# A change to a kernel

A Trainium2 kernel in raw Bass. Each change is traced through the code before it is run; then its result is given, and at the end why.

## The inputs

From the reference program:

~~~python
kernel_name = 'mk_seq_postln_d1_jaxref_r2_486bb3'
~~~

The reference program's inputs, by name, type and shape:

~~~text
L0_attn_x: float32 [8, 1024, 512]
L0_attn_W_in: float32 [512, 2048]
L0_attn_b_in: float32 [2048]
L0_attn_conv_w: float32 [1024, 1, 4]
L0_attn_conv_b: float32 [1024]
L0_attn_A: float32 [1024, 16]
L0_attn_C: float32 [1024, 16]
L0_attn_Dp: float32 [1024]
L0_attn_W_out: float32 [1024, 512]
L0_attn_b_out: float32 [512]
L0_ffn_ln_gamma: float32 [512]
L0_ffn_ln_beta: float32 [512]
L0_ffn_fc1_q: int32 [512, 2048]
L0_ffn_fc1_scales: float32 [4, 2048]
L0_ffn_fc1_bias: float32 [2048]
L0_ffn_fc2_q: int32 [2048, 512]
L0_ffn_fc2_scales: float32 [16, 512]
L0_ffn_fc2_bias: float32 [512]
~~~

## The kernel

This version passes the check below. Parts that the changes do not touch are left out, as marked.

~~~python
from contextlib import ExitStack
import concourse.bass as bass
from concourse import mybir
F32 = mybir.dt.float32
F16 = mybir.dt.float16
I32 = mybir.dt.int32
ALU = mybir.AluOpType
ACT = mybir.ActivationFunctionType
P = 128
B, L, D = 8, 1024, 512
E, NS, KC = 1024, 16, 4
F, G = 2048, 128
T = 64
TOK = B * T
CHUNKS = L // T
TT = TOK // P
KD, KE, KF = D // P, E // P, F // P
PAD = KC - 1
W_SCALE = 64.0
C_SCALE = 16.0
GATE_SCALE = 2.0 * C_SCALE
EPS = 1e-5
COL_BIN = 0
COL_CW = COL_BIN + 2 * KE
COL_CB = COL_CW + KE * KC
COL_DP = COL_CB + KE
COL_GAM = COL_DP + KE
COL_BET = COL_GAM + KD
# ... lines 29 to 31 left out
NPAR = COL_S2 + KF * KD
LAG = 2
STEPS = KF + LAG
ACT_K = KF // 2
SEL_W = 2 * P - NS
STEP_U = 6
STEP_SEL = 8
STEP_CHAIN = 9
CHAIN_PER = 6
STEP_R2 = 0
STEP_OUT = 5
STEP_X1B = 11
STEP_XB = 16
STEP_PREP = 15
R_LOOP = (4, CHUNKS - 1)
def chain_in_a(s):
    if s < STEP_CHAIN:
        return 0, 0
    return (s - STEP_CHAIN) * CHAIN_PER, (s - STEP_CHAIN + 1) * CHAIN_PER
CHAIN_B = (STEPS - STEP_CHAIN) * CHAIN_PER
def on_dve(k, m):
    return m < 2 or (m == 2 and k >= ACT_K)
def n_zdve(k, m):
    return 2 * k + max(0, k - ACT_K) + m + 1
def n_zact(k, m):
    return 2 * k + (m - 2) + 1 if k < ACT_K else 2 * ACT_K + (k - ACT_K) + 1
def n_zadd(k, m):
    return n_zact(k, m) - 2
N_ZDVE, N_ZACT, N_ZADD = n_zdve(KF - 1, 2), n_zact(KF - 1, 3), n_zadd(KF - 1, 3)
def seq_block_kernel(nc, xT_d, x_d, win_d, wout_d, q1_d, q2_d, par_d, bout_d, b2_d, a_d, ct_d,
                     selu_d, selh_d, ident_d, out_d):
    ctx = ExitStack()
    with ctx:
        def sb(name, shape, dt):
            return ctx.enter_context(nc.sbuf_tensor(name, shape, dt))
        def sem(name):
            return ctx.enter_context(nc.semaphore(name))
        win = sb("win", [P, 2, KD, 2 * E], F16)
        wout = sb("wout", [P, 2, KE, D], F16)
        q1 = sb("q1", [P, KD, F], F16)
        q2 = sb("q2", [P, KF, D], F16)
# ... lines 73 to 80 left out
        bout = sb("bout", [P, D], F32)
        b2h = sb("b2h", [P, D], F32)
        neg_half = sb("neg_half", [P, TT], F32)
        xT_raw = sb("xT_raw", [P, KD, TOK], F32)
        xT = sb("xT", [P, 2, KD, TOK], F16)
        xp = sb("xp", [P, KE, B, PAD + T], F32)
        xc = sb("xc", [P, KE, B, T], F32)
        conv_acc = sb("conv_acc", [P, 2, B, T], F32)
        u_part = conv_acc[:, 0, :, :].rearrange("p b t -> p (b t)")
        u_sb = sb("u_sb", [P, T], F32)
        h_sb = sb("h_sb", [P, 1 + T], F32)
        h_hi = sb("h_hi", [P, T], F16)
# ... lines 93 to 111 left out
        acc_bank = [ctx.enter_context(nc.psum_tensor(f"acc{n}", [P, 512], F32)) for n in range(4)]
        work = [ctx.enter_context(nc.psum_tensor(f"work{n}", [P, 512], F32)) for n in range(4)]
        FC1_BANK, FC2_BANK, MISC, ZBANK = (0, 1, 2, 0), (1, 2, 0, 1), 2, 3
        s_par = sem("params_loaded")
        s_const = sem("consts_loaded")
        s_stage = [sem(f"stage_loaded{n}") for n in range(2)]
        s_wconv_hi = sem("weights_hi_part")
        s_wconv = sem("weights_converted")
        s_wq = sem("ffn_converted")
        s_setup = sem("setup_done")
        s_pool0 = sem("pool_setup")
        s_ct = sem("ct_step")
        s_xraw = sem("xT_loaded")
        s_xhi = sem("xT_hi")
        s_xlo = sem("xT_lo_dve")
        s_xlo2 = sem("xT_lo_pool")
        s_xres_in = sem("x_loaded")
        s_xb = sem("x_plus_bias")
        s_xp_ps = sem("xp_psum")
        s_xp = sem("xp_ready")
        s_conv = sem("conv_step")
# ... lines 133 to 135 left out
        s_U_ps = sem("u_psum")
# ... lines 137 to 142 left out
        s_z_ps = sem("z_psum")
# ... lines 144 to 178 left out
        stage = [x1b[:, :, :].rearrange("p a b -> p (a b)"), ffn_tmp[:, :, :].rearrange("p a b -> p (a b)")]
        ct_raw = zT[0:3 * NS, 0:2, :].rearrange("p a b -> p (a b)")
        def wait(eng, s, chunk, per, n):
            v = chunk * per + n
            if isinstance(v, int) and v <= 0:
                return
            eng.wait_ge(s, v)
        def col(c):
            return par[:, c:c + 1]
        def heads(ap):
            return ap.rearrange("p (b t) -> p b t", b=B)
        def prep_m(r):
            return 2 * r if not isinstance(r, int) or r < CHUNKS else 2 * r - 1
        def prep_f(r):
            return 2 * r - 1 if not isinstance(r, int) or r > 0 else 0
        class Round:
            def __init__(self, r):
                known = isinstance(r, int)
                self.r, self.f, self.m, self.b, self.d = r, r, r - 1, r - 2, r - 3
                self.has_f, self.has_m, self.has_b, self.has_d = (
                    not known or 0 <= r - n < CHUNKS for n in range(4))
                self.has_next = not known or r + 1 < CHUNKS
        def rounds(eng, body):
            for r in range(R_LOOP[0]):
                body(Round(r))
            with eng.Fori(*R_LOOP) as r:
                body(Round(r))
            for r in range(R_LOOP[1], CHUNKS + 3):
                body(Round(r))
        PIECES = [("win_x", 0), ("win_x", 1), ("win_z", 0), ("win_z", 1), ("wout", 0), ("wout", 1)] \
            + [("q1", g) for g in range(4)] + [("q2", g) for g in range(4)]
        N_FLOAT = 6
        def stage_src(kind, n):
            if kind == "win_x":
                return win_d[:, 2 * n:2 * n + 2, 0:E]
# ... lines 214 to 220 left out
        block = ctx.enter_context(nc.Block())
        @block.sync
        def _(sp):
            def load_xT(c):
                sp.dma_start(xT_raw[:, :, :], xT_d[c]).then_inc(s_xraw, 16)
            def load_piece(n):
                kind, k = PIECES[n]
                if n >= N_FLOAT + 2:
                    sp.wait_ge(s_wq, n - 2 - N_FLOAT + 1)
                elif n >= 2:
                    sp.wait_ge(s_wconv, n - 2 + 1)
                dst = stage[n % 2]
                if n >= N_FLOAT:
                    dst = dst.bitcast(I32)
                src = stage_src(kind, k)
                if kind != "q1":
                    dst = dst.rearrange("p (a b) -> p a b", a=src.shape[1])
                sp.dma_start(dst, src).then_inc(s_stage[n % 2], 16)
            def raw_used(q):
                wait(sp, s_xhi, q, 4, 4)
                wait(sp, s_xlo, q, 2, 2)
                wait(sp, s_xlo2, q, 2, 2)
            sp.dma_start(par[:, :], par_d).then_inc(s_par, 16)
            load_piece(0)
            load_xT(0)
            load_piece(1)
            for dst, src in ((a_sb[:, :, :], a_d), (selu[:, :], selu_d), (selh[:, :, :, :], selh_d),
                             (ct_raw, ct_d), (ident[:, :], ident_d), (bout[:, :], bout_d), (b2h[:, :], b2_d)):
                sp.dma_start(dst, src).then_inc(s_const, 16)
            for n in range(2, N_FLOAT):
                load_piece(n)
            def body(R):
                if R.has_m:
                    raw_used(prep_f(R.r) if R.has_f else prep_m(R.r - 1))
                    load_xT(R.m)
                if R.has_next:
                    raw_used(prep_m(R.r) if R.has_m else prep_f(R.r))
                    load_xT(R.r + 1)
                if not R.has_m and R.has_f:
                    for n in range(N_FLOAT, len(PIECES)):
                        load_piece(n)
                if R.has_d:
                    wait(sp, s_on, R.d, 4, 4)
                    sp.dma_start(out_d[R.d], x1b[:, :, :]).then_inc(s_out, 16)
                if R.has_m:
                    wait(sp, s_x1b, R.b, 4, 4)
                    sp.dma_start(xr[:, :, :], x_d[R.m]).then_inc(s_xres_in, 16)
            rounds(sp, body)
            sp.wait_ge(s_out, 16 * CHUNKS)
        @block.scalar
        def _(act):
            def x_hi(q, k):
                if k == 0:
                    wait(act, s_xraw, q, 16, 16)
                nc.scalar.activation(xT[:, 0, k, :], xT_raw[:, k, :], ACT.Copy).then_inc(s_xhi, 1)
            def xp_evac(c, e):
                wait(act, s_xp_ps, c, 8, e + 1)
                wait(act, s_xc, c - 1, 8, e + 1)
                nc.scalar.activation(xp[:, e, :, PAD:PAD + T], heads(work[(ZBANK, 0)[e % 2]][:, :]), ACT.Identity,
                                     bias=col(COL_BIN + e), scale=1.0 / W_SCALE).then_inc(s_xp, 1)
            def xc_copy(c, e):
                wait(act, s_conv, c, 5 * KE, 10 * (e // 2) + 9 + e % 2)
                wait(act, s_v, c - 1, 8, e + 1)
                nc.scalar.activation(xc[:, e, :, :], xp[:, e, :, PAD:PAD + T], ACT.Copy).then_inc(s_xc, 1)
            def ln_apply(c, n, t, dst, src, done):
                wait(act, s_nm[n], c, 1, 1)
                nc.scalar.activation(dst[:, t, :], src[:, t, :], ACT.Identity, bias=nmr[:, n, t:t + 1],
                                     scale=rstd[:, n, t:t + 1]).then_inc(done, 1)
# ... lines 289 to 347 left out
            def h3_evac(c):
                wait(act, s_h_ps, c, 1, 1)
                wait(act, s_c_ps, c - 1, 8, 8)
                nc.scalar.activation(h3[:, :], work[MISC][0:3 * NS, :], ACT.Copy).then_inc(s_h3, 1)
            def gate_tanh(c, e):
                wait(act, s_z_ps, c, 8, e + 1)
                wait(act, s_y, c, 8, e)
                nc.scalar.activation(gth[:, :], work[ZBANK][:, :], ACT.Tanh,
                                     bias=bz_half[:, e:e + 1], scale=0.5 / W_SCALE).then_inc(s_th, 1)
            def body(R):
                if R.has_m:
                    for t in range(CHAIN_B, T):
                        h_step(R.m, t)
                for e in range(KE):
                    if R.has_f:
                        xp_evac(R.f, e)
                    if R.has_b and e == 1:
                        for t in range(TT):
                            ln_apply(R.b, 0, t, xr, xr, s_x1)
                    if R.has_b and e == 4:
                        for t in range(TT):
                            if t == 0:
                                wait(act, s_flo, R.d, KF, KF)
                            ln_apply(R.b, 1, t, nrm, xr, s_n)
                    if R.has_m and e == 4:
                        h3_evac(R.m)
                    if R.has_b and e == 5:
                        for k in range(KD):
                            nT_evac(R.b, k)
                if R.has_m:
                    if R.has_f:
                        wait(act, s_xp_ps, R.f, 8, 8)
                    else:
                        wait(act, s_z_ps, R.m - 1, 8, 8)
                    for k in range(KD):
                        x_hi(prep_m(R.r), k)
                for s in range(STEPS):
                    if R.has_b and s < KF:
                        fc1_first(R.b, s)
                    if R.has_f and s == STEP_U + 1:
                        u_part_evac(R.f)
                    if R.has_f and s == STEP_SEL + 1:
                        carry(R.f)
                        u_evac(R.f)
                    a, z = chain_in_a(s) if R.has_f else (0, 0)
                    if R.has_b and 1 <= s <= KF:
                        silu(R.b, s - 1)
                    for t in range(a, z):
                        h_step(R.f, t)
                    if R.has_b and s >= LAG:
                        for m in range(2, KD):
                            if not on_dve(s - LAG, m):
                                fc2_read(R.b, s - LAG, m)
                    if R.has_m and (s == 0 or (s % 2 == 1 and s < 2 * KE - 1)):
                        gate_tanh(R.m, (s + 1) // 2)
                    if R.has_f and s % 2 == 0 and 2 <= s:
                        xc_copy(R.f, s // 2 - 1)
                    if R.has_d and s == STEP_OUT:
                        for t in range(TT):
                            ln_apply(R.d, 2, t, x1b, x1b, s_on)
                    if R.has_next and s == STEP_PREP:
                        if R.has_m:
                            wait(act, s_z_ps, R.m, 8, 8)
                        else:
                            wait(act, s_xp_ps, R.f, 8, 8)
                        for k in range(KD):
                            x_hi(prep_f(R.r + 1), k)
            nc.scalar.preload_act_table_set("silu_and_others")
            for k in range(KD):
                x_hi(0, k)
            act.wait_ge(s_par, 16)
            act.wait_ge(s_setup, 4)
            rounds(act, body)
        @block.vector
        def _(dve):
            def setup():
                dve.wait_ge(s_par, 16)
                nc.vector.tensor_scalar(bz_half[:, :], par[:, COL_BIN + KE:COL_BIN + 2 * KE], 0.5, None,
                                        ALU.mult).then_inc(s_setup, 1)
                nc.vector.memset(xp[:, :, :, 0:PAD], 0.0).then_inc(s_setup, 1)
                nc.vector.memset(h_sb[:, T:T + 1], 0.0).then_inc(s_setup, 1)
                nc.vector.tensor_scalar(dp_sc[:, :], par[:, COL_DP:COL_DP + KE], C_SCALE, None,
                                        ALU.mult).then_inc(s_setup, 1)
            def setup_ct():
                dve.wait_ge(s_const, 16 * 7)
                nc.vector.tensor_scalar(ct3[:, :], ct_raw, C_SCALE, None, ALU.mult).then_inc(s_ct, 1)
                dve.wait_ge(s_ct, 1)
                lo = slice(2 * NS, 3 * NS)
                nc.vector.scalar_tensor_tensor(ct3[lo, :], ct_raw[lo, :], C_SCALE, ct3[lo, :],
                                               ALU.mult, ALU.subtract).then_inc(s_ct, 1)
            def split_piece(n):
                kind, k = PIECES[n]
                dve.wait_ge(s_stage[n % 2], 16 * (n // 2 + 1))
                if kind == "wout":
                    hi, lo = (wout[:, q, 4 * k:4 * k + 4, :] for q in range(2))
                    raw = stage[n % 2].rearrange("p (a b) -> p a b", a=4)
                else:
                    at = 0 if kind == "win_x" else E
                    hi, lo = (win[:, q, 2 * k:2 * k + 2, at:at + E] for q in range(2))
                    raw = stage[n % 2].rearrange("p (a b) -> p a b", a=2)
                nc.vector.tensor_scalar(hi, raw, W_SCALE, None, ALU.mult).then_inc(s_wconv_hi, 1)
                dve.wait_ge(s_wconv_hi, n + 1)
                nc.vector.scalar_tensor_tensor(lo, raw, W_SCALE, hi, ALU.mult, ALU.subtract)\
                    .then_inc(s_wconv, 1)
            def x_lo(q, k):
                wait(dve, s_xhi, q, 4, k + 1)
                nc.vector.tensor_tensor(xT[:, 1, k, :], xT_raw[:, k, :], xT[:, 0, k, :], ALU.subtract)\
                    .then_inc(s_xlo, 1)
            def conv_step(c, pair, j):
                per, at = 5 * KE, 10 * pair
                for i in range(2):
                    e = 2 * pair + i
                    x, acc = xp[:, e], conv_acc[:, i]
                    if j == 0:
                        wait(dve, s_xp, c, 8, e + 1)
                        if pair > 0:
                            wait(dve, s_conv, c, per, at - 1 + i)
                        else:
                            wait(dve, s_U_ps, c - 1, 1, 1)
                        nc.vector.tensor_scalar(acc, x[:, :, 0:T], col(COL_CW + KC * e), col(COL_CB + e),
                                                ALU.mult, ALU.add).then_inc(s_conv, 1)
                        continue
                    wait(dve, s_conv, c, per, at + 2 * j - 1 + i)
                    if j < KC - 1:
                        nc.vector.scalar_tensor_tensor(acc, x[:, :, j:j + T], col(COL_CW + KC * e + j), acc,
                                                       ALU.mult, ALU.add).then_inc(s_conv, 1)
                    elif j == KC - 1:
                        nc.vector.tensor_copy(x[:, :, 0:PAD], x[:, :, T:T + PAD]).then_inc(s_conv, 1)
                    else:
                        nc.vector.scalar_tensor_tensor(x[:, :, PAD:PAD + T], x[:, :, PAD:PAD + T],
                                                       col(COL_CW + KC * e + PAD), acc,
                                                       ALU.mult, ALU.add).then_inc(s_conv, 1)
            def ln_stats(c, n, src, src_sem, t):
                wait(dve, src_sem, c, 4, t + 1)
                nc.vector.bn_stats(stats[:, n, t, :], src[:, t, :]).then_inc(s_st[n], 1)
            def ln_finish(c, n):
                for t in range(TT):
                    dve.wait_ge(s_setup, 4)
                    wait(dve, s_st[n], c, 4, t + 1)
                    nc.vector.bn_aggr(mv[:, n, t, :], stats[:, n, t, :]).then_inc(s_mv[n], 1)
                wait(dve, s_mv[n], c, 4, 4)
                nc.vector.tensor_scalar(veps[:, n, :], mv[:, n, :, 1], EPS, None, ALU.add).then_inc(s_ve[n], 1)
            def ln_shift(c, n):
                wait(dve, s_rs[n], c, 1, 1)
                nc.vector.scalar_tensor_tensor(nmr[:, n, :], mv[:, n, :, 0], -1.0, rstd[:, n, :],
                                               ALU.mult, ALU.mult).then_inc(s_nm[n], 1)
# ... lines 494 to 498 left out
            def residual2(c, t):
                wait(dve, s_zt_ps, c, 4, t + 1)
                wait(dve, s_x1b, c, 4, t + 1)
                nc.vector.scalar_tensor_tensor(x1b[:, t, :], acc_bank[t][:, :], 0.5,
                                               x1b[:, t, :], ALU.mult, ALU.add).then_inc(s_r2, 1)
            def nT_lo(c, k):
                wait(dve, s_nt, c, 4, k + 1)
                nc.vector.tensor_tensor(nT[:, 1, k, :], tmp[:, k % 2, :], nT[:, 0, k, :], ALU.subtract)\
                    .then_inc(s_nlo, 1)
# ... lines 508 to 531 left out
            def h_parts(c):
                wait(dve, s_h, c, T + 1, T + 1)
                wait(dve, s_h_ps, c - 1, 1, 1)
                nc.vector.tensor_copy(h_hi[:, :], h_sb[:, 1:T + 1]).then_inc(s_hhi, 1)
                wait(dve, s_hhi, c, 1, 1)
                nc.vector.tensor_tensor(h_lo[:, :], h_sb[:, 1:T + 1], h_hi[:, :], ALU.subtract).then_inc(s_hlo, 1)
# ... lines 538 to 544 left out
            def gate(c, e):
# ... lines 546 to 554 left out
                else:
                    wait(dve, s_ok, c - 1, KE - 1, KE - 2 + e)
                nc.vector.tensor_copy(y_ring[:, e % 3, 0, :], gy[:, :]).then_inc(s_yhi, 1)
            def body(R):
                if R.has_b:
                    for t in range(TT):
                        residual(R.b, t)
                        ln_stats(R.b, 0, xr, s_r, t)
                    ln_finish(R.b, 0)
                if R.has_m:
                    h_parts(R.m)
                if R.has_b:
                    ln_shift(R.b, 0)
                if R.has_f:
                    for j in range(5):
                        conv_step(R.f, 0, j)
                if R.has_b:
                    for t in range(TT):
                        ln_stats(R.b, 1, xr, s_x1, t)
                    ln_finish(R.b, 1)
                    ln_shift(R.b, 1)
                if R.has_f:
                    for j in range(5):
                        conv_step(R.f, 1, j)
                if R.has_b:
                    for k in range(KD):
                        nT_lo(R.b, k)
                if R.has_m:
                    for k in (0, 2):
                        x_lo(prep_m(R.r), k)
                for s in range(STEPS):
                    if R.has_m and (s == 1 or (s % 2 == 0 and 2 <= s < 2 * KE)):
                        gate_v(R.m, s // 2)
                    if R.has_b and s < KF:
                        fc1_groups(R.b, s)
                    if R.has_f and s < 5:
                        conv_step(R.f, 2 + 2 * s // 5, 2 * s % 5)
                    if R.has_b and s >= LAG:
                        for m in range(3):
                            if on_dve(s - LAG, m):
                                fc2_add(R.b, s - LAG, m)
                    if R.has_m and (s == 1 or (s % 2 == 0 and 2 <= s < 2 * KE)):
                        gate(R.m, s // 2)
                    if R.has_f and s < 5:
                        conv_step(R.f, 2 + (2 * s + 1) // 5, (2 * s + 1) % 5)
                    if R.has_d and STEP_R2 <= s < STEP_R2 + TT:
                        residual2(R.d, s - STEP_R2)
                        ln_stats(R.d, 2, x1b, s_r2, s - STEP_R2)
                        if s == STEP_R2 + TT - 1:
                            ln_finish(R.d, 2)
                    if R.has_d and s == STEP_R2 + TT:
                        ln_shift(R.d, 2)
                    if R.has_next and s == STEP_PREP + 1:
                        for k in (0, 2):
                            x_lo(prep_f(R.r + 1), k)
            setup()
            for n in range(2):
                split_piece(n)
            for k in (0, 2):
                x_lo(0, k)
            for n in range(2, N_FLOAT):
                split_piece(n)
            setup_ct()
            rounds(dve, body)
        @block.gpsimd
        def _(pool):
            def x_lo(q, k):
                wait(pool, s_xhi, q, 4, k + 1)
                nc.gpsimd.tensor_tensor(xT[:, 1, k, :], xT_raw[:, k, :], xT[:, 0, k, :], ALU.subtract)\
                    .then_inc(s_xlo2, 1)
            def x_bias(c, t):
                wait(pool, s_xres_in, c, 16, 16)
                nc.gpsimd.tensor_tensor(xr[:, t, :], xr[:, t, :], bout[:, :], ALU.add).then_inc(s_xb, 1)
            def ln_rstd(c, n):
                wait(pool, s_ve[n], c, 1, 1)
                nc.gpsimd.tensor_tensor(rstd[:, n, :], veps[:, n, :], neg_half[:, :], ALU.pow)\
                    .then_inc(s_rs[n], 1)
            def x1_bias(c, t):
                wait(pool, s_x1, c, 4, t + 1)
                wait(pool, s_out, c - 1, 16, 16)
                nc.gpsimd.tensor_tensor(x1b[:, t, :], xr[:, t, :], b2h[:, :], ALU.add).then_inc(s_x1b, 1)
            def silu_lo(c, s):
                wait(pool, s_fhi, c, KF, s + 1)
                nc.gpsimd.tensor_tensor(f_ring[:, s % 3, 1, :], fs[:, s % 2, :], f_ring[:, s % 3, 0, :],
                                        ALU.subtract).then_inc(s_flo, 1)
            def fc2_add(c, k, m):
                wait(pool, s_za, c, N_ZACT, n_zact(k, m))
                if k >= 2:
                    wait(pool, s_zp, c, N_ZADD, n_zadd(k - 1, m))
                nc.gpsimd.tensor_tensor(zT[:, m, :], zT[:, m, :], tmp[:, m - 2, :], ALU.add).then_inc(s_zp, 1)
            def y_lo(c, e):
                wait(pool, s_yhi, c, 8, e + 1)
                nc.gpsimd.tensor_tensor(y_ring[:, e % 3, 1, :], gy[:, :], y_ring[:, e % 3, 0, :],
                                        ALU.subtract).then_inc(s_ylo, 1)
            def body(R):
                if R.has_b:
                    ln_rstd(R.b, 0)
                    ln_rstd(R.b, 1)
                if R.has_m:
                    for k in (1, 3):
                        x_lo(prep_m(R.r), k)
                if R.has_f and not R.has_m:
                    for n in range(N_FLOAT, len(PIECES)):
                        kind, g = PIECES[n]
                        pool.wait_ge(s_stage[n % 2], 16 * (n // 2 + 1))
                        raw = stage[n % 2].bitcast(I32)
                        dst = q1[:, g, :]
                        if kind == "q2":
                            raw, dst = raw.rearrange("p (a b) -> p a b", a=4), q2[:, 4 * g:4 * g + 4, :]
                        nc.gpsimd.tensor_scalar(dst, raw, -128.0, 1.0, ALU.add, ALU.mult).then_inc(s_wq, 1)
                for s in range(STEPS):
                    if R.has_b and 1 <= s <= KF:
                        silu_lo(R.b, s - 1)
                    if R.has_m and (s == 1 or (s % 2 == 0 and 2 <= s < 2 * KE)):
                        y_lo(R.m, s // 2)
                    if R.has_b and s > LAG:
                        for m in range(2, KD):
                            if not on_dve(s - LAG, m):
                                fc2_add(R.b, s - LAG, m)
                    if R.has_d and s == STEP_R2 + TT - 1:
                        ln_rstd(R.d, 2)
                    if R.has_b and STEP_X1B <= s < STEP_X1B + TT:
                        x1_bias(R.b, s - STEP_X1B)
                    if R.has_m and s >= STEP_XB:
                        for t in (2 * (s - STEP_XB), 2 * (s - STEP_XB) + 1):
                            x_bias(R.m, t)
                    if R.has_next and s == STEP_PREP + 1:
                        for k in (1, 3):
                            x_lo(prep_f(R.r + 1), k)
            nc.gpsimd.memset(neg_half[:, :], -0.5).then_inc(s_pool0, 1)
            for k in (1, 3):
                x_lo(0, k)
            pool.wait_ge(s_const, 16 * 7)
            nc.gpsimd.tensor_scalar(b2h[:, :], b2h[:, :], 0.5, 0.0, ALU.mult, ALU.add).then_inc(s_pool0, 1)
            pool.wait_ge(s_pool0, 2)
            rounds(pool, body)
        @block.tensor
        def _(pe):
            def three(out, lhs_hi, lhs_lo, rhs_hi, rhs_lo, start, stop):
                nc.tensor.matmul(out, lhs_hi, rhs_hi, start=start, stop=False)
                nc.tensor.matmul(out, lhs_hi, rhs_lo, start=False, stop=False)
                return nc.tensor.matmul(out, lhs_lo, rhs_hi, start=False, stop=stop)
            def xT_ready(q, k):
                wait(pe, s_xhi, q, 4, k + 1)
                if k % 2 == 0:
                    wait(pe, s_xlo, q, 2, k // 2 + 1)
                else:
                    wait(pe, s_xlo2, q, 2, k // 2 + 1)
            def in_proj(out, e, k):
                w = slice(e * P, (e + 1) * P)
                return three(out, win[:, 0, k, w], win[:, 1, k, w], xT[:, 0, k, :], xT[:, 1, k, :],
                             k == 0, k == KD - 1)
            def x_proj(R, e):
                if e >= 2:
                    wait(pe, s_xp, R.f, 8, e - 1)
                elif e == 0:
                    wait(pe, s_th, R.b, 8, 8)
                elif R.has_d:
                    wait(pe, s_zd, R.d, N_ZDVE, N_ZDVE)
                for k in range(KD):
                    if e == 0:
                        xT_ready(prep_f(R.r), k)
                    mm = in_proj(work[(ZBANK, 0)[e % 2]][:, :], e, k)
                mm.then_inc(s_xp_ps, 1)
            def turn_back(R, t):
                wait(pe, s_zd, R.d, N_ZDVE, N_ZDVE)
                wait(pe, s_zp, R.d, N_ZADD, N_ZADD)
                if R.has_b:
                    wait(pe, s_r, R.b, 4, t + 1)
                else:
                    wait(pe, s_r2, R.d - 1, 4, 4)
                for k in range(KD):
                    mm = nc.tensor.transpose(acc_bank[t][:, k * P:(k + 1) * P], zT[:, k, t * P:(t + 1) * P],
                                             ident[:, :])
                mm.then_inc(s_zt_ps, 1)
            def norm_T(R, k):
                if k == 0:
                    wait(pe, s_n, R.b, 4, 4)
                    if R.has_d:
                        wait(pe, s_za, R.d, N_ZACT, N_ZACT)
                elif k == 1:
                    if R.has_m:
                        wait(pe, s_h3, R.m, 1, 1)
                    else:
                        wait(pe, s_v, R.b, 8, 8)
                        wait(pe, s_zd, R.d, N_ZDVE, N_ZDVE)
                else:
                    wait(pe, s_nt, R.b, 4, k - 1)
                for t in range(TT):
                    mm = nc.tensor.transpose(work[1 + k % 2][:, t * P:(t + 1) * P], nrm[:, t, k * P:(k + 1) * P],
                                             ident[:, :])
                mm.then_inc(s_nt_ps, 1)
# ... lines 747 to 836 left out
            def h_select(R):
# ... lines 838 to 843 left out
                for b in range(B):
# ... lines 845 to 847 left out
                    mm = nc.tensor.matmul(o, selh[:, 1, b, :], h_lo[:, :], start=False, stop=b == B - 1,
                                          skip_group_check=True)
                mm.then_inc(s_h_ps, 1)
            def z_proj(R, e, k):
                if k == 0:
# ... lines 853 to 855 left out
                        wait(pe, s_xp, R.f, 8, 7)
                    else:
                        wait(pe, s_th, R.b, 8, 8)
                if e == 0:
                    xT_ready(prep_m(R.r), k)
                mm = in_proj(work[ZBANK][:, :], KE + e, k)
                if k == KD - 1:
                    mm.then_inc(s_z_ps, 1)
            def ch_proj(R, e):
                if e == 0:
# ... lines 866 to 874 left out
            def out_proj(R, k, t):
# ... lines 876 to 887 left out
                if k == KE - 1:
                    mm.then_inc(s_o_ps, 1)
                elif t == TT - 1:
                    mm.then_inc(s_ok, 1)
            def body(R):
                for e in range(KE):
                    if R.has_f:
                        x_proj(R, e)
                    if R.has_m and e == 3:
                        h_select(R)
                    if R.has_b and e == 5:
                        for k in range(KD):
                            norm_T(R, k)
                    if R.has_d and e == 6:
                        for t in range(TT):
                            turn_back(R, t)
                for i in range(2):
                    products(R, 0, i)
                if R.has_m:
                    for k in range(KD):
                        z_proj(R, 0, k)
                    ch_proj(R, 0)
                for e in range(1, KE + 1):
                    for i in range(4):
                        if R.has_m and e < KE:
                            z_proj(R, e, i)
                        products(R, 2 * e - 1, i)
                    if R.has_m and e < KE:
                        ch_proj(R, e)
                    for i in range(4):
                        if R.has_m and e >= 2:
                            out_proj(R, e - 2, i)
                        products(R, 2 * e, i)
                    if R.has_f and 2 * e == STEP_U:
                        u_proj(R)
                    if R.has_f and 2 * e == STEP_SEL:
                        u_select(R)
                for i in range(4):
                    if R.has_m:
                        out_proj(R, KE - 1, i)
                    products(R, STEPS - 1, i)
            pe.wait_ge(s_wconv, 2)
            pe.wait_ge(s_const, 16 * 7)
            body(Round(0))
            pe.wait_ge(s_wconv, N_FLOAT)
            pe.wait_ge(s_ct, 2)
            pe.wait_ge(s_wq, len(PIECES) - N_FLOAT)
            for r in range(1, R_LOOP[0]):
                body(Round(r))
            with pe.Fori(*R_LOOP) as r:
                body(Round(r))
            for r in range(R_LOOP[1], CHUNKS + 3):
                body(Round(r))
def kernel(**inputs):
# ... lines 942 to 951 left out
    A = v["L0_attn_A"]
# ... lines 953 to 985 left out
    for name, a in arrays.items():
        a = np.ascontiguousarray(a)
        feed[f"{name}_dram"] = a
        args.append(nc.dram_tensor(f"{name}_dram", a.shape, mybir.dt.from_np(a.dtype), kind="ExternalInput").ap())
    args.append(nc.dram_tensor("out_dram", (CHUNKS, P, TT, D), F32, kind="ExternalOutput").ap())
# ... lines 991 to 995 left out
~~~

## The check

Each version is built for the chip and then run in the instruction-level simulator with its race detector on. The run must end, and the outputs must be finite and agree with the reference within bounds. A version can fail by a data race, a semaphore race, a deadlock, NaN or inf, wrong values, a read of memory that it has not written, or a refusal by the build. The simulator fills memory that was never written with NaN and refuses most reads of bytes that still belong to an earlier tile. The race detector takes semaphore waits and drains, with what follows from them, as order. Queue order serves between TensorE's matmuls and transposes, except in the row-tile case below; on another engine it does not order a compute instruction's write after an earlier compute instruction's read, whatever the distance. It also counts as data races, when nothing orders them, two engines on one PSUM bank and 32-partition quadrant, reads included; two matmuls from different row tiles of one tiling mode into one bank and quadrant; and two Pool instructions in which different Q7 cores both read or both write the same 16 partitions, the cores being counted from each operand's start partition. A wait on an engine's compute instruction covers its earlier compute instructions. Most reads of SBUF or PSUM bytes last written under another tensor's name are refused, padding included.

## Change 1, to the kernel above

~~~diff
--- before.py
+++ after.py
@@ -34,21 +34,27 @@
 STEPS = KF + LAG
 ACT_K = KF // 2
 SEL_W = 2 * P - NS
-STEP_U = 6
-STEP_SEL = 8
-STEP_CHAIN = 9
-CHAIN_PER = 6
+CONV_B = 13
+CONV_A = {0: 2, 1: 1, 3: 1, 5: 2, 7: 1}
+STEP_U = 8
+STEP_SEL = 10
+STEP_CHAIN = 11
+CHAIN_PER = 8
 STEP_R2 = 0
 STEP_OUT = 5
-STEP_X1B = 11
-STEP_XB = 16
-STEP_PREP = 15
-R_LOOP = (4, CHUNKS - 1)
+STEP_X1B = 7
+STEP_XB = 13
+STEP_PREP = 14
+STEP_PREP2 = 16
+R_LOOP = (4, CHUNKS - 2)
 def chain_in_a(s):
     if s < STEP_CHAIN:
         return 0, 0
-    return (s - STEP_CHAIN) * CHAIN_PER, (s - STEP_CHAIN + 1) * CHAIN_PER
-CHAIN_B = (STEPS - STEP_CHAIN) * CHAIN_PER
+    return min(T, (s - STEP_CHAIN) * CHAIN_PER), min(T, (s - STEP_CHAIN + 1) * CHAIN_PER)
+CHAIN_B = min(T, (STEPS - STEP_CHAIN) * CHAIN_PER)
+def conv_in_a(s):
+    a = CONV_B + sum(CONV_A.get(q, 0) for q in range(s))
+    return [divmod(n, 5) for n in range(a, a + CONV_A.get(s, 0))]
 def on_dve(k, m):
     return m < 2 or (m == 2 and k >= ACT_K)
 def n_zdve(k, m):
@@ -81,11 +87,11 @@
         bout = sb("bout", [P, D], F32)
         b2h = sb("b2h", [P, D], F32)
         neg_half = sb("neg_half", [P, TT], F32)
-        xT_raw = sb("xT_raw", [P, KD, TOK], F32)
-        xT = sb("xT", [P, 2, KD, TOK], F16)
+        xT_ring = sb("xT_ring", [P, 2, 2, KD, TOK], F16)
         xp = sb("xp", [P, KE, B, PAD + T], F32)
         xc = sb("xc", [P, KE, B, T], F32)
         conv_acc = sb("conv_acc", [P, 2, B, T], F32)
+        xT_raw = conv_acc[:, :, :, :].rearrange("p a b t -> p a (b t)")
         u_part = conv_acc[:, 0, :, :].rearrange("p b t -> p (b t)")
         u_sb = sb("u_sb", [P, T], F32)
         h_sb = sb("h_sb", [P, 1 + T], F32)
@@ -123,8 +129,7 @@
         s_ct = sem("ct_step")
         s_xraw = sem("xT_loaded")
         s_xhi = sem("xT_hi")
-        s_xlo = sem("xT_lo_dve")
-        s_xlo2 = sem("xT_lo_pool")
+        s_xlo = sem("xT_lo")
         s_xres_in = sem("x_loaded")
         s_xb = sem("x_plus_bias")
         s_xp_ps = sem("xp_psum")
@@ -187,13 +192,12 @@
             return par[:, c:c + 1]
         def heads(ap):
             return ap.rearrange("p (b t) -> p b t", b=B)
-        def prep_m(r):
-            return 2 * r if not isinstance(r, int) or r < CHUNKS else 2 * r - 1
-        def prep_f(r):
-            return 2 * r - 1 if not isinstance(r, int) or r > 0 else 0
         class Round:
-            def __init__(self, r):
+            def __init__(self, r, odd=None):
                 known = isinstance(r, int)
+                odd = r % 2 if known else odd
+                self.first, self.second = known and r == 0, known and r == 1
+                self.slot_f, self.slot_m = odd, 1 - odd
                 self.r, self.f, self.m, self.b, self.d = r, r, r - 1, r - 2, r - 3
                 self.has_f, self.has_m, self.has_b, self.has_d = (
                     not known or 0 <= r - n < CHUNKS for n in range(4))
@@ -201,8 +205,9 @@
         def rounds(eng, body):
             for r in range(R_LOOP[0]):
                 body(Round(r))
-            with eng.Fori(*R_LOOP) as r:
-                body(Round(r))
+            with eng.Fori(*R_LOOP, 2) as r:
+                body(Round(r, 0))
+                body(Round(r + 1, 1))
             for r in range(R_LOOP[1], CHUNKS + 3):
                 body(Round(r))
         PIECES = [("win_x", 0), ("win_x", 1), ("win_z", 0), ("win_z", 1), ("wout", 0), ("wout", 1)] \
@@ -221,8 +226,13 @@
         block = ctx.enter_context(nc.Block())
         @block.sync
         def _(sp):
-            def load_xT(c):
-                sp.dma_start(xT_raw[:, :, :], xT_d[c]).then_inc(s_xraw, 16)
+            def load_xT(c, half):
+                if half == 0:
+                    wait(sp, s_U_ps, c - 1, 1, 1)
+                else:
+                    wait(sp, s_xhi, c, 4, 2)
+                    wait(sp, s_xlo, c, 4, 2)
+                sp.dma_start(xT_raw, xT_d[c][:, 2 * half:2 * half + 2, :]).then_inc(s_xraw, 16)
             def load_piece(n):
                 kind, k = PIECES[n]
                 if n >= N_FLOAT + 2:
@@ -236,43 +246,40 @@
                 if kind != "q1":
                     dst = dst.rearrange("p (a b) -> p a b", a=src.shape[1])
                 sp.dma_start(dst, src).then_inc(s_stage[n % 2], 16)
-            def raw_used(q):
-                wait(sp, s_xhi, q, 4, 4)
-                wait(sp, s_xlo, q, 2, 2)
-                wait(sp, s_xlo2, q, 2, 2)
             sp.dma_start(par[:, :], par_d).then_inc(s_par, 16)
+            load_xT(0, 0)
             load_piece(0)
-            load_xT(0)
+            load_xT(0, 1)
             load_piece(1)
             for dst, src in ((a_sb[:, :, :], a_d), (selu[:, :], selu_d), (selh[:, :, :, :], selh_d),
                              (ct_raw, ct_d), (ident[:, :], ident_d), (bout[:, :], bout_d), (b2h[:, :], b2_d)):
                 sp.dma_start(dst, src).then_inc(s_const, 16)
-            for n in range(2, N_FLOAT):
-                load_piece(n)
             def body(R):
-                if R.has_m:
-                    raw_used(prep_f(R.r) if R.has_f else prep_m(R.r - 1))
-                    load_xT(R.m)
-                if R.has_next:
-                    raw_used(prep_m(R.r) if R.has_m else prep_f(R.r))
-                    load_xT(R.r + 1)
-                if not R.has_m and R.has_f:
+                if R.first:
+                    for n in range(2, N_FLOAT):
+                        load_piece(n)
+                if R.second:
                     for n in range(N_FLOAT, len(PIECES)):
                         load_piece(n)
                 if R.has_d:
                     wait(sp, s_on, R.d, 4, 4)
                     sp.dma_start(out_d[R.d], x1b[:, :, :]).then_inc(s_out, 16)
+                if R.has_next:
+                    load_xT(R.r + 1, 0)
                 if R.has_m:
                     wait(sp, s_x1b, R.b, 4, 4)
                     sp.dma_start(xr[:, :, :], x_d[R.m]).then_inc(s_xres_in, 16)
+                if R.has_next:
+                    load_xT(R.r + 1, 1)
             rounds(sp, body)
             sp.wait_ge(s_out, 16 * CHUNKS)
         @block.scalar
         def _(act):
-            def x_hi(q, k):
-                if k == 0:
-                    wait(act, s_xraw, q, 16, 16)
-                nc.scalar.activation(xT[:, 0, k, :], xT_raw[:, k, :], ACT.Copy).then_inc(s_xhi, 1)
+            def x_hi(c, slot, k):
+                if k % 2 == 0:
+                    wait(act, s_xraw, c, 32, 16 * (k // 2 + 1))
+                    wait(act, s_z_ps, c - 2, 8, 8)
+                nc.scalar.activation(xT_ring[:, slot, 0, k, :], xT_raw[:, k % 2, :], ACT.Copy).then_inc(s_xhi, 1)
             def xp_evac(c, e):
                 wait(act, s_xp_ps, c, 8, e + 1)
                 wait(act, s_xc, c - 1, 8, e + 1)
@@ -361,26 +368,19 @@
                 for e in range(KE):
                     if R.has_f:
                         xp_evac(R.f, e)
-                    if R.has_b and e == 1:
+                    if R.has_b and e == 2:
                         for t in range(TT):
                             ln_apply(R.b, 0, t, xr, xr, s_x1)
-                    if R.has_b and e == 4:
+                    if R.has_m and e == 3:
+                        h3_evac(R.m)
+                    if R.has_b and e == 5:
                         for t in range(TT):
                             if t == 0:
                                 wait(act, s_flo, R.d, KF, KF)
                             ln_apply(R.b, 1, t, nrm, xr, s_n)
-                    if R.has_m and e == 4:
-                        h3_evac(R.m)
-                    if R.has_b and e == 5:
-                        for k in range(KD):
+                    if R.has_b and e in (5, 6):
+                        for k in (2 * (e - 5), 2 * (e - 5) + 1):
                             nT_evac(R.b, k)
-                if R.has_m:
-                    if R.has_f:
-                        wait(act, s_xp_ps, R.f, 8, 8)
-                    else:
-                        wait(act, s_z_ps, R.m - 1, 8, 8)
-                    for k in range(KD):
-                        x_hi(prep_m(R.r), k)
                 for s in range(STEPS):
                     if R.has_b and s < KF:
                         fc1_first(R.b, s)
@@ -405,16 +405,13 @@
                     if R.has_d and s == STEP_OUT:
                         for t in range(TT):
                             ln_apply(R.d, 2, t, x1b, x1b, s_on)
-                    if R.has_next and s == STEP_PREP:
-                        if R.has_m:
-                            wait(act, s_z_ps, R.m, 8, 8)
-                        else:
-                            wait(act, s_xp_ps, R.f, 8, 8)
-                        for k in range(KD):
-                            x_hi(prep_f(R.r + 1), k)
+                    for half in range(2):
+                        if R.has_next and s == (STEP_PREP, STEP_PREP2)[half]:
+                            for k in (2 * half, 2 * half + 1):
+                                x_hi(R.r + 1, R.slot_m, k)
             nc.scalar.preload_act_table_set("silu_and_others")
             for k in range(KD):
-                x_hi(0, k)
+                x_hi(0, 0, k)
             act.wait_ge(s_par, 16)
             act.wait_ge(s_setup, 4)
             rounds(act, body)
@@ -449,10 +446,6 @@
                 dve.wait_ge(s_wconv_hi, n + 1)
                 nc.vector.scalar_tensor_tensor(lo, raw, W_SCALE, hi, ALU.mult, ALU.subtract)\
                     .then_inc(s_wconv, 1)
-            def x_lo(q, k):
-                wait(dve, s_xhi, q, 4, k + 1)
-                nc.vector.tensor_tensor(xT[:, 1, k, :], xT_raw[:, k, :], xT[:, 0, k, :], ALU.subtract)\
-                    .then_inc(s_xlo, 1)
             def conv_step(c, pair, j):
                 per, at = 5 * KE, 10 * pair
                 for i in range(2):
@@ -463,7 +456,8 @@
                         if pair > 0:
                             wait(dve, s_conv, c, per, at - 1 + i)
                         else:
-                            wait(dve, s_U_ps, c - 1, 1, 1)
+                            wait(dve, s_xhi, c, 4, 4)
+                            wait(dve, s_xlo, c, 4, 4)
                         nc.vector.tensor_scalar(acc, x[:, :, 0:T], col(COL_CW + KC * e), col(COL_CB + e),
                                                 ALU.mult, ALU.add).then_inc(s_conv, 1)
                         continue
@@ -555,6 +549,10 @@
                 else:
                     wait(dve, s_ok, c - 1, KE - 1, KE - 2 + e)
                 nc.vector.tensor_copy(y_ring[:, e % 3, 0, :], gy[:, :]).then_inc(s_yhi, 1)
+            def conv_b(R, a, z):
+                if R.has_f:
+                    for n in range(a, z):
+                        conv_step(R.f, *divmod(n, 5))
             def body(R):
                 if R.has_b:
                     for t in range(TT):
@@ -565,38 +563,37 @@
                     h_parts(R.m)
                 if R.has_b:
                     ln_shift(R.b, 0)
-                if R.has_f:
-                    for j in range(5):
-                        conv_step(R.f, 0, j)
+                conv_b(R, 0, 2)
                 if R.has_b:
                     for t in range(TT):
                         ln_stats(R.b, 1, xr, s_x1, t)
                     ln_finish(R.b, 1)
+                conv_b(R, 2, 3)
+                if R.has_b:
                     ln_shift(R.b, 1)
-                if R.has_f:
-                    for j in range(5):
-                        conv_step(R.f, 1, j)
+                conv_b(R, 3, 8)
                 if R.has_b:
-                    for k in range(KD):
+                    for k in range(2):
                         nT_lo(R.b, k)
-                if R.has_m:
-                    for k in (0, 2):
-                        x_lo(prep_m(R.r), k)
+                conv_b(R, 8, 10)
+                if R.has_b:
+                    for k in range(2, KD):
+                        nT_lo(R.b, k)
+                conv_b(R, 10, CONV_B)
                 for s in range(STEPS):
                     if R.has_m and (s == 1 or (s % 2 == 0 and 2 <= s < 2 * KE)):
                         gate_v(R.m, s // 2)
                     if R.has_b and s < KF:
                         fc1_groups(R.b, s)
-                    if R.has_f and s < 5:
-                        conv_step(R.f, 2 + 2 * s // 5, 2 * s % 5)
                     if R.has_b and s >= LAG:
                         for m in range(3):
                             if on_dve(s - LAG, m):
                                 fc2_add(R.b, s - LAG, m)
                     if R.has_m and (s == 1 or (s % 2 == 0 and 2 <= s < 2 * KE)):
                         gate(R.m, s // 2)
-                    if R.has_f and s < 5:
-                        conv_step(R.f, 2 + (2 * s + 1) // 5, (2 * s + 1) % 5)
+                    if R.has_f:
+                        for pair, j in conv_in_a(s):
+                            conv_step(R.f, pair, j)
                     if R.has_d and STEP_R2 <= s < STEP_R2 + TT:
                         residual2(R.d, s - STEP_R2)
                         ln_stats(R.d, 2, x1b, s_r2, s - STEP_R2)
@@ -604,24 +601,20 @@
                             ln_finish(R.d, 2)
                     if R.has_d and s == STEP_R2 + TT:
                         ln_shift(R.d, 2)
-                    if R.has_next and s == STEP_PREP + 1:
-                        for k in (0, 2):
-                            x_lo(prep_f(R.r + 1), k)
+                if R.first:
+                    for n in range(2, N_FLOAT):
+                        split_piece(n)
+                    setup_ct()
             setup()
             for n in range(2):
                 split_piece(n)
-            for k in (0, 2):
-                x_lo(0, k)
-            for n in range(2, N_FLOAT):
-                split_piece(n)
-            setup_ct()
             rounds(dve, body)
         @block.gpsimd
         def _(pool):
-            def x_lo(q, k):
-                wait(pool, s_xhi, q, 4, k + 1)
-                nc.gpsimd.tensor_tensor(xT[:, 1, k, :], xT_raw[:, k, :], xT[:, 0, k, :], ALU.subtract)\
-                    .then_inc(s_xlo2, 1)
+            def x_lo(c, slot, k):
+                wait(pool, s_xhi, c, 4, k + 1)
+                nc.gpsimd.tensor_tensor(xT_ring[:, slot, 1, k, :], xT_raw[:, k % 2, :], xT_ring[:, slot, 0, k, :],
+                                        ALU.subtract).then_inc(s_xlo, 1)
             def x_bias(c, t):
                 wait(pool, s_xres_in, c, 16, 16)
                 nc.gpsimd.tensor_tensor(xr[:, t, :], xr[:, t, :], bout[:, :], ALU.add).then_inc(s_xb, 1)
@@ -646,23 +639,21 @@
                 wait(pool, s_yhi, c, 8, e + 1)
                 nc.gpsimd.tensor_tensor(y_ring[:, e % 3, 1, :], gy[:, :], y_ring[:, e % 3, 0, :],
                                         ALU.subtract).then_inc(s_ylo, 1)
+            def ffn_weights(n):
+                kind, g = PIECES[n]
+                pool.wait_ge(s_stage[n % 2], 16 * (n // 2 + 1))
+                raw = stage[n % 2].bitcast(I32)
+                dst = q1[:, g, :]
+                if kind == "q2":
+                    raw, dst = raw.rearrange("p (a b) -> p a b", a=4), q2[:, 4 * g:4 * g + 4, :]
+                nc.gpsimd.tensor_scalar(dst, raw, -128.0, 1.0, ALU.add, ALU.mult).then_inc(s_wq, 1)
             def body(R):
                 if R.has_b:
                     ln_rstd(R.b, 0)
                     ln_rstd(R.b, 1)
-                if R.has_m:
-                    for k in (1, 3):
-                        x_lo(prep_m(R.r), k)
-                if R.has_f and not R.has_m:
-                    for n in range(N_FLOAT, len(PIECES)):
-                        kind, g = PIECES[n]
-                        pool.wait_ge(s_stage[n % 2], 16 * (n // 2 + 1))
-                        raw = stage[n % 2].bitcast(I32)
-                        dst = q1[:, g, :]
-                        if kind == "q2":
-                            raw, dst = raw.rearrange("p (a b) -> p a b", a=4), q2[:, 4 * g:4 * g + 4, :]
-                        nc.gpsimd.tensor_scalar(dst, raw, -128.0, 1.0, ALU.add, ALU.mult).then_inc(s_wq, 1)
                 for s in range(STEPS):
+                    if R.second and s < len(PIECES) - N_FLOAT:
+                        ffn_weights(N_FLOAT + s)
                     if R.has_b and 1 <= s <= KF:
                         silu_lo(R.b, s - 1)
                     if R.has_m and (s == 1 or (s % 2 == 0 and 2 <= s < 2 * KE)):
@@ -675,15 +666,15 @@
                         ln_rstd(R.d, 2)
                     if R.has_b and STEP_X1B <= s < STEP_X1B + TT:
                         x1_bias(R.b, s - STEP_X1B)
-                    if R.has_m and s >= STEP_XB:
-                        for t in (2 * (s - STEP_XB), 2 * (s - STEP_XB) + 1):
-                            x_bias(R.m, t)
-                    if R.has_next and s == STEP_PREP + 1:
-                        for k in (1, 3):
-                            x_lo(prep_f(R.r + 1), k)
+                    if R.has_m and STEP_XB <= s < STEP_XB + TT:
+                        x_bias(R.m, s - STEP_XB)
+                    for half in range(2):
+                        if R.has_next and s == (STEP_PREP, STEP_PREP2)[half]:
+                            for k in (2 * half, 2 * half + 1):
+                                x_lo(R.r + 1, R.slot_m, k)
             nc.gpsimd.memset(neg_half[:, :], -0.5).then_inc(s_pool0, 1)
-            for k in (1, 3):
-                x_lo(0, k)
+            for k in range(KD):
+                x_lo(0, 0, k)
             pool.wait_ge(s_const, 16 * 7)
             nc.gpsimd.tensor_scalar(b2h[:, :], b2h[:, :], 0.5, 0.0, ALU.mult, ALU.add).then_inc(s_pool0, 1)
             pool.wait_ge(s_pool0, 2)
@@ -694,16 +685,10 @@
                 nc.tensor.matmul(out, lhs_hi, rhs_hi, start=start, stop=False)
                 nc.tensor.matmul(out, lhs_hi, rhs_lo, start=False, stop=False)
                 return nc.tensor.matmul(out, lhs_lo, rhs_hi, start=False, stop=stop)
-            def xT_ready(q, k):
-                wait(pe, s_xhi, q, 4, k + 1)
-                if k % 2 == 0:
-                    wait(pe, s_xlo, q, 2, k // 2 + 1)
-                else:
-                    wait(pe, s_xlo2, q, 2, k // 2 + 1)
-            def in_proj(out, e, k):
+            def in_proj(out, slot, e, k):
                 w = slice(e * P, (e + 1) * P)
-                return three(out, win[:, 0, k, w], win[:, 1, k, w], xT[:, 0, k, :], xT[:, 1, k, :],
-                             k == 0, k == KD - 1)
+                return three(out, win[:, 0, k, w], win[:, 1, k, w], xT_ring[:, slot, 0, k, :],
+                             xT_ring[:, slot, 1, k, :], k == 0, k == KD - 1)
             def x_proj(R, e):
                 if e >= 2:
                     wait(pe, s_xp, R.f, 8, e - 1)
@@ -713,8 +698,9 @@
                     wait(pe, s_zd, R.d, N_ZDVE, N_ZDVE)
                 for k in range(KD):
                     if e == 0:
-                        xT_ready(prep_f(R.r), k)
-                    mm = in_proj(work[(ZBANK, 0)[e % 2]][:, :], e, k)
+                        wait(pe, s_xhi, R.f, 4, k + 1)
+                        wait(pe, s_xlo, R.f, 4, k + 1)
+                    mm = in_proj(work[(ZBANK, 0)[e % 2]][:, :], R.slot_f, e, k)
                 mm.then_inc(s_xp_ps, 1)
             def turn_back(R, t):
                 wait(pe, s_zd, R.d, N_ZDVE, N_ZDVE)
@@ -856,9 +842,7 @@
                         wait(pe, s_xp, R.f, 8, 7)
                     else:
                         wait(pe, s_th, R.b, 8, 8)
-                if e == 0:
-                    xT_ready(prep_m(R.r), k)
-                mm = in_proj(work[ZBANK][:, :], KE + e, k)
+                mm = in_proj(work[ZBANK][:, :], R.slot_m, KE + e, k)
                 if k == KD - 1:
                     mm.then_inc(s_z_ps, 1)
             def ch_proj(R, e):
@@ -895,12 +879,12 @@
                         x_proj(R, e)
                     if R.has_m and e == 3:
                         h_select(R)
-                    if R.has_b and e == 5:
-                        for k in range(KD):
-                            norm_T(R, k)
-                    if R.has_d and e == 6:
+                    if R.has_d and e == 5:
                         for t in range(TT):
                             turn_back(R, t)
+                    if R.has_b and e in (5, 6):
+                        for k in (2 * (e - 5), 2 * (e - 5) + 1):
+                            norm_T(R, k)
                 for i in range(2):
                     products(R, 0, i)
                 if R.has_m:
@@ -931,11 +915,13 @@
             body(Round(0))
             pe.wait_ge(s_wconv, N_FLOAT)
             pe.wait_ge(s_ct, 2)
+            body(Round(1))
             pe.wait_ge(s_wq, len(PIECES) - N_FLOAT)
-            for r in range(1, R_LOOP[0]):
+            for r in range(2, R_LOOP[0]):
                 body(Round(r))
-            with pe.Fori(*R_LOOP) as r:
-                body(Round(r))
+            with pe.Fori(*R_LOOP, 2) as r:
+                body(Round(r, 0))
+                body(Round(r + 1, 1))
             for r in range(R_LOOP[1], CHUNKS + 3):
                 body(Round(r))
 def kernel(**inputs):
~~~

### Trace

1. Hunks in order.
- Constants: conv split `CONV_B = 13` and `CONV_A`, `STEP_U` 8, `STEP_SEL` 10, chain from 11 at 8 per step, new X1B/XB/PREP steps, `R_LOOP = (4, CHUNKS - 2)`.
- SBUF: `xT_raw` and `xT` go. `xT_ring` arrives, and `xT_raw` becomes a view of `conv_acc`.
- Semaphores: `s_xlo2` goes.
- `Round` gets slots and `first`/`second`. `rounds` takes stride 2 with two bodies.
- sync: half loads, pieces 2..5 in round 0, pieces 6..13 in round 1.
- scalar: `x_hi` with slots, LayerNorm and h3 moved, preparation in two halves.
- vector: `x_lo` removed, conv interleaved, `split_piece` 2..5 and `setup_ct` at the end of round 0.
- gpsimd: all four `x_lo`, and `ffn_weights` in round 1.
- tensor: `xT_ready` removed, slots added, `turn_back` before `norm_T`, `norm_T` split, loop stride 2.

2. Loop cover. CHUNKS=16. Static rounds are 0..3. `Fori(4, 14, 2)` gives r=4,6,..12 with bodies r and r+1, so 4..13. The tail is 14..18. The last round that needs anything is d=15, at r=18. Every round runs once, and the slots 0 and 1 match the parity of r.

3. Space and shapes. `xT_raw` freed 4·512·4 = 8192 bytes per partition. `xT` went from 8192 to 2·2·4·512·2 = 16384. The net is 0. `conv_acc` is [P,2,8,64] fp32, viewed as [P,2,512], and `xT_d[c][:, 2h:2h+2, :]` has the same shape. The view keeps the name `conv_acc`, so no read is under a foreign name.

4. Conv count. 13 + 2+1+1+2+1 = 20 = 4 pairs × 5. Step 0 gives n=13,14; step 1 gives 15; step 3 gives 16; step 5 gives 17,18; step 7 gives 19. `conv_b` ranges 0-2, 2-3, 3-8, 8-10, 10-13 are contiguous. Order is kept, so the `s_conv` values 10·pair+2j-1+i still hold, and `s_conv` reaches 40 at step 7.

5. Chain. Steps 11..17 give 7·8 = 56 and `CHAIN_B` = 56, so 56..63 run at the start of the next round. `carry` and `u_evac` sit at s=11, ahead of `h_step` in the same step. No step is skipped.

6. Can the DMA into `xT_raw` land over live `conv_acc`? Half 0 of chunk c waits `s_U_ps` ≥ c. The old vector code waited on this same value before overwriting `conv_acc[:, 0]`, the home of `u_part`. `u_select`, where that increment should sit, is left out. Half `[:, 1]` is last read by conv pair 3, `s_conv` 40. u needs the convolved e=7, though `u_proj` is unseen. Half 1 waits `s_xhi` ≥ 4c+2 and `s_xlo` ≥ 4c+2, so both readers of half 0 are finished.

7. Can conv write before the raw data is consumed? Pair 0, j=0 now waits `s_xhi` and `s_xlo` at 4c+4, which are the last scalar and Pool reads. The replaced U wait survives transitively: `s_xhi` follows `s_xraw`, which follows the DMA, which the sync engine issued after `s_U_ps`.

8. Is `s_xraw` shared by two DMAs in flight? The Trainium skill's DMA page says early engine increments of a second DMA can fill the count. Half 1 is issued only after `s_xhi` shows half 0 landed. The next half 0 follows U of a chunk whose conv waited on `s_xhi`. One is in flight at a time, with values 32c+16 and 32c+32.

9. Ring slot reuse. In round r, `x_hi(R.r + 1, R.slot_m, k)` writes slot 1-odd, the parity of r+1. Chunk r-1 was there, and `z_proj(R.m)` reads it in this very round. `wait(act, s_z_ps, c - 2, 8, 8)` with c=r+1 asks for 8(r-1)+8, which is exactly the last z group of chunk r-1. For c=0 and 1 the value is ≤0 and both slots are fresh. Pool's `x_lo` follows `s_xhi`, so it inherits that order. `x_proj` reads slot odd, chunk r.

10. Does that wait deadlock? z group e=7 runs on TensorE at step 13, needing tanh e=6 at scalar step 11. `x_hi` comes at scalar step 14, after `gate_tanh` 7 at step 13. It closes.

11. Sync order in a middle round, r=8: out(5) after scalar step 5; xT(9) half 0 after U(8), TensorE step 10; xr(7) after `s_x1b` of chunk 6, Pool steps 7..10; half 1 after `s_xlo` 38, Pool step 14. Pool step 7 needs out(5), already ahead. Pool step 13 `x_bias` needs xr(7), whose waits end at Pool step 10. Scalar step 16 needs half 1, whose Pool producer at step 14 needs only scalar step 14. No cycle appears.

12. Start. Sync: xT(0) half 0, piece 0, half 1 (needs `x_hi` and `x_lo` 0,1, both in the prologues), piece 1. Round 0: piece 4 waits `s_wconv` 3, from the end of vector round 0, which needs only xp of chunk 0. Then xT(1), which scalar step 14 of round 0 waits for, and vector does not depend on scalar beyond evacuations. TensorE finishes round 0 with win_x only (`s_wconv` 2), then waits 6 and `s_ct` 2.

13. Round 1: pieces 6 and 7 wait `s_wconv` 5 and 6; piece 8 waits `s_wq` 1, and so on to 13. Pool converts one per step 0..7. Only the later sync loads are delayed on the sync queue, first needed at Pool step 13. TensorE waits `s_wq` 8 before round 2, the first with b.

14. Are the staging bytes busy in round 1? `stage[0]` is `x1b`, first written by `x1_bias` in round 2, step 7. Pool's queue alone does not order that write after its own stage read. `silu_lo` has by then waited on `s_fhi`, which derives from fc1 after `s_wq` 8. `stage[1]` is `ffn_tmp`; its uses are not all printed, though the visible `fs` use is for b. `ct_raw` in `zT` is read at the end of round 0, ahead of any b.

15. Removed waits. `xT_ready` in `z_proj` also ordered TensorE after scalar evacuations. ZBANK keeps `s_xp` 7 or `s_th`. Work bank 2 was used by `norm_T` k=3; the waits of fc1 and of the c projection are left out. Pool's early `x_lo` wait covered nothing printed that `s_ve`, `s_fhi` and `s_x1` do not.

16. Moved LayerNorm pieces. Vector: two conv steps, stats 1 (needs `s_x1`, scalar e=2), then up to n=7 (xp 2,3). Scalar e=3 `h3_evac` needs `h_select`, fed by `h_parts`, earlier on vector. Scalar e=5 needs `ln_shift(b,1)`, ahead of xp 3. TensorE `norm_T` 2 waits `s_nt` 1, scalar e=5, before e=6. In order.

17. xr overwrite with X1B at step 7: the xr DMA waits `s_x1b`, and Pool had waited on `s_fhi`, after scalar's `ln_apply(b,1)` read of xr. Closed.

18. MISC use at steps 8 and 10: bank 2 serves FC2 m=1, always on vector, so crossing `ACT_K` does not change its reader. `misc_free` itself is unseen.

19. Weighing. No printed line fails. The riskiest access is the half-0 DMA into `conv_acc`, closed by `wait(sp, s_U_ps, c - 1, 1, 1)`. The residue is unseen waits around MISC and `ffn_tmp`. The forecast is a pass.

Verdict before the run: it passes the check (chance of passing: 84 in 100).

### Result

The version passed the check.

## Why change 1 passed

A near version deadlocked:

~~~text
DeadlockException: Deadlock detected!
simulate(): machine quiescent with 17 timeline(s) still parked — deadlock:
  core 0 I-10165: parked on SemWait { wait: SyncWait { sync_type: semaphore, id: 133, ant_name: Some("y_hi"), wait_mode: sem_ge_imm, wait_value: Some(1), wait_reg: None }, receive_overhead_ns: 35 }
  core 0 I-11805: parked on SemWait { wait: SyncWait { sync_type: semaphore, id: 106, ant_name: Some("ffn_converted"), wait_mode: sem_ge_imm, wait_value: Some(8), wait_reg: None }, receive_overhead_ns: 12 }
[cut]
~~~

From that version to this one:

~~~diff
--- before.py
+++ after.py
@@ -916,6 +916,7 @@
             pe.wait_ge(s_wconv, N_FLOAT)
             pe.wait_ge(s_ct, 2)
+            body(Round(1))
             pe.wait_ge(s_wq, len(PIECES) - N_FLOAT)
-            for r in range(1, R_LOOP[0]):
+            for r in range(2, R_LOOP[0]):
                 body(Round(r))
             with pe.Fori(*R_LOOP, 2) as r:
~~~

The change moves the FFN weight conversion into Pool's round 1, mixed with gating work: `if R.second and s < len(PIECES) - N_FLOAT:` runs `ffn_weights` in steps 0 to 7, ahead of `y_lo(R.m, s // 2)` in those steps that have one (1, 2, 4 and 6). In round 1, m=0 exists. Pool converts pieces 6 and 7 in steps 0 and 1, then `y_lo(0, 0)` waits for `s_yhi` at 1. `s_wq` can be at most 2 there. That `y_hi` increment comes from vector's `gate`, which depends on the z projection that TensorE issues in round 1 (the middle waits are partly left out).

The passing order is `body(Round(1))`, then `pe.wait_ge(s_wq, len(PIECES) - N_FLOAT)`. TensorE supplies z first, so Pool can go on to all 8 pieces. Round 1 has no b; round 2 is the first that does.

The near version waited for 8 before round 1. Its message shows both ends: `y_hi` parked at 1 and `ffn_converted` parked at 8. In the kernel before the change, Pool converted all eight pieces in round 0, with no `y_lo` among them, so the early wait was safe.

The deciding rule comes from the code: a wait must not precede work that its own increments depend on. The message confirms it.

The trace in hindsight. The forecast was right. Step 13 decided it: eight conversions in Pool steps 0..7, and "TensorE waits `s_wq` 8 before round 2". It stopped short of the cycle: it never set `y_lo` at Pool step 1, with `s_yhi` at 1, between the second and third conversions. "Only the later sync loads are delayed" leaves out `y_lo` and what waits for it; no cycle closes there because of the moved wait.

Steps 6, 14, 15 and 17 rest partly on left-out lines (`u_select`, fc1, `silu`). Step 18 guesses how the bank tuples are indexed and omits that `FC1_BANK` also holds a 2. The pass settles the doubts about MISC and `ffn_tmp` for the simulator only; a chip was not run.

To carry over. When setup work is moved into a round and interleaved with that round's own waits, check that the engine waiting for the full setup count first issues whatever those interleaved waits need.
